# A change to a kernel

A Trainium2 kernel in Tile for eight cores. Each change is traced through the code before it is run; then its result is given, and at the end why.

## The inputs

From the reference program:

~~~python
kernel_name = 'mk_flamingo_gated_d1_seqx_r4_4456f3'
~~~

The reference program's inputs, by name, type and shape, before any split over the cores:

~~~text
x: bfloat16 [32, 112, 512]
ctx_512: bfloat16 [32, 375, 128]
g_xattn: bfloat16 [1]
g_ffn: bfloat16 [1]
L0_xattn_Wq: bfloat16 [2048, 512]
L0_xattn_w_kc_q: bfloat16 [16, 128, 384]
L0_xattn_w_kc_kv: bfloat16 [16, 128, 128]
L0_xattn_W_qr: bfloat16 [16, 384, 64]
L0_xattn_W_kr: bfloat16 [16, 128, 64]
L0_xattn_Wo: bfloat16 [512, 2048]
L0_ffn_w1: bfloat16 [2048, 512]
L0_ffn_w2: bfloat16 [512, 2048]
~~~

## The kernel

This version passes the check below.

~~~python
import contextlib
import numpy as np
import concourse.bass as bass
import concourse.tile as tile
from concourse import mybir
from concourse.libnrt import PhysicalAddress, get_dma_mask_from_physical, logical_to_physical_core_id
BF = mybir.dt.bfloat16
F32 = mybir.dt.float32
F16 = mybir.dt.float16
I16 = mybir.dt.int16
I32 = mybir.dt.int32
AF = mybir.ActivationFunctionType
ALU = mybir.AluOpType
AX = mybir.AxisListType
ALL = [list(range(8))]
C8 = ("core_a", "core_b", "hbm")
B, S, L, D, DC, H, CQ, R = 4, 112, 375, 512, 128, 16, 384, 64
T = B * S
HID = 2048
MAGIC = 1536.0
LAG = 4
SUM_LO, SUM_HI = 1e-25, 1e25
def input_shard_spec():
    return {
        "x": (C8, None, None),
        "ctx_512": (C8, None, None),
        "L0_xattn_Wq": (("core_a", "core_b"), "hbm"),
        "L0_xattn_w_kc_kv": (C8, None, None),
        "L0_xattn_W_qr": (C8, None, None),
        "L0_xattn_W_kr": (C8, None, None),
        "L0_xattn_Wo": (None, C8),
        "L0_ffn_w1": (C8, None),
        "L0_ffn_w2": (C8, None),
    }
def _tables():
    import ml_dtypes
    def rope(length, dim):
        inv = (1.0 / 10000.0 ** (np.arange(0, dim, 2, dtype=np.float32) / np.float32(dim))).astype(np.float32)
        f = np.arange(length, dtype=np.float32)[:, None] * inv[None, :]
        return np.repeat(np.sin(f), 2, -1), np.repeat(np.cos(f), 2, -1)
    sq, cq = rope(S, CQ)
    chunks = [np.arange(0, 128), np.r_[128:192, 320:384], np.arange(192, 320)]
    idx = np.arange(CQ)
    part = (idx + 192) % CQ
    sgn = np.where(idx < 192, 1.0, -1.0)
    sp = sq[:, part] * sgn[None, :]
    cos = np.stack([cq[:, c].T for c in chunks], 1)
    sin = np.stack([sp[:, c].T for c in chunks], 1)
    qt = np.stack([cos, sin], 1).astype(ml_dtypes.bfloat16)
    sk, ck = rope(L, DC)
    sks = sk * np.where(np.arange(DC) < 64, -1.0, 1.0)[None, :]
    kt = np.stack([ck.reshape(125, 3, DC), sks.reshape(125, 3, DC)], 1).astype(ml_dtypes.bfloat16)
    return qt, kt, np.eye(128).astype(ml_dtypes.bfloat16)
def kernel(tc, ins, outs):
    nc = tc.nc
    out = outs[0]
    qt_np, kt_np, id_np = _tables()
    qt_d = nc.inline_tensor(qt_np.reshape(128, -1), name="qrope_tab")
    kt_d = nc.inline_tensor(kt_np.reshape(125, -1), name="krope_tab")
    id_d = nc.inline_tensor(id_np, name="ident_tab")
    PS = bass.MemoryType.PSUM
    pid = nc.sync.partition_id()
    V, A, G, PE = nc.vector, nc.scalar, nc.gpsimd, nc.tensor
    with contextlib.ExitStack() as es:
        const = es.enter_context(tc.tile_pool(name="const", bufs=1))
        pA = es.enter_context(tc.tile_pool(name="psA", bufs=4, space=PS))
        pB = es.enter_context(tc.tile_pool(name="psB", bufs=2, space=PS))
        pC = es.enter_context(tc.tile_pool(name="psC", bufs=2, space=PS))
        def psA(shape, dt=F32):
            return pA.tile(shape, dt, name="pa_t", tag="a")
        def psB(shape, dt=F32):
            return pB.tile(shape, dt, name="pb_t", tag="b")
        def psC(shape, dt=F32):
            return pC.tile(shape, dt, name="pc_t", tag="c")
        exp_ = es.enter_context(tc.tile_pool(name="ex", bufs=3))
        pa_cm = tc.tile_pool(name="pa", bufs=1)
        pa = pa_cm.__enter__()
        pw_cm = tc.tile_pool(name="pwq", bufs=1)
        pwq = pw_cm.__enter__()
        dmy = const.tile([128, 2], F32, name="dmy")
        wz = const.tile([128, 512], BF, name="wz")
        def warm(n, cols=512):
            for _ in range(n):
                PE.matmul(psA([128, 512])[:, 0:cols], wz[:, 0:128], wz[:, 0:cols], start=True, stop=True)
        def ordered(*engines):
            return tc.manual_schedule(engines={getattr(mybir.EngineType, e) for e in engines})
        xt = const.tile([S, B, D], BF, name="xt")
        xv = ins["x"].rearrange("b p d -> p b d")
        nc.sync.dma_start(out=xt[:, 0:2], in_=xv[:, 0:2])
        A.dma_start(out=xt[:, 2:4], in_=xv[:, 2:4])
        wqs = pwq.tile([128, 4, 256], BF, name="wqs", tag="s0")
        A.dma_start(out=wqs[:], in_=ins["L0_xattn_Wq"].rearrange("(h p) d -> p h d", p=128))
        ident = const.tile([128, 128], BF, name="ident")
        nc.sync.dma_start(out=ident[:], in_=id_d[:, :])
        wqr = pa.tile([128, 6, R], BF, name="wqr")
        nc.sync.dma_start(out=wqr[:], in_=ins["L0_xattn_W_qr"].rearrange("h q r -> (h q) r").rearrange("(c p) r -> p c r", p=128))
        wkr = pa.tile([128, 2, R], BF, name="wkr")
        nc.sync.dma_start(out=wkr[:], in_=ins["L0_xattn_W_kr"].rearrange("h d r -> d h r"))
        wkq = [pa.tile([128, 4, CQ], BF, name=f"wkq{i}") for i in range(4)]
        wkqv = ins["L0_xattn_w_kc_q"].rearrange("(a p) k q -> p k a q", p=4)
        wkc = [pa.tile([128, 4, 2, 64], BF, name=f"wkc{i}") for i in range(4)]
        qtab = pa.tile([128, 2, 3, S], BF, name="qtab")
        ctx = pa.tile([125, B, 3, DC], BF, name="ctx")
        ktab = pa.tile([125, 2, 3, DC], BF, name="ktab")
        nc.sync.dma_start(out=wkq[0][:], in_=wkqv[0])
        nc.sync.dma_start(out=qtab[:].rearrange("p a b c -> p (a b c)"), in_=qt_d[:, :])
        nc.sync.dma_start(out=wkq[1][:], in_=wkqv[1])
        gx = const.tile([128, 2], BF, name="gx")
        nc.sync.dma_start(out=gx[:, 0:1], in_=ins["g_xattn"][:].partition_broadcast(128))
        nc.sync.dma_start(out=gx[:, 1:2], in_=ins["g_ffn"][:].partition_broadcast(128))
        late = []
        late.append(nc.sync.dma_start(out=wkq[2][:], in_=wkqv[2]))
        late.append(nc.sync.dma_start(out=wkq[3][:], in_=wkqv[3]))
        late.append(nc.sync.dma_start(out=ctx[:], in_=ins["ctx_512"].rearrange("b (p c) d -> p b c d", p=125)))
        late.append(nc.sync.dma_start(out=ktab[:].rearrange("p a b c -> p (a b c)"), in_=kt_d[:, :]))
        wo = pwq.tile([128, 4, 256], BF, name="wo", tag="s2")
        late.append(nc.sync.dma_start(out=wo[:], in_=ins["L0_xattn_Wo"].rearrange("(c p) k -> p c k", p=128)))
        wkv = pa.tile([128, 2, DC], BF, name="wkv")
        late.append(nc.sync.dma_start(out=wkv[:], in_=ins["L0_xattn_w_kc_kv"].rearrange("h k d -> k h d")))
        mhalf = const.tile([128, 4], F32, name="mhalf")
        ones = const.tile([128, 128], F32, name="ones")
        kvr = const.tile([125, B, 3, 130], BF, name="kvr")
        kvT = const.tile([128, B, 3, 125], BF, name="kvT")
        def gather(dst, src):
            with tc.collective(replica_groups=ALL, shared_outs=[dst], sems=1) as cc:
                (recv,) = cc.sems
                inc = cc.remote_dma_broadcast_einops(dst, src, remote_sem=recv, repeat="R p f -> S p R f")
                cc.wait_inc(recv, inc, acquire=[dst])
        wqT_mine = [pa.tile([128, 256], BF, name=f"wqTm{p}") for p in range(4)]
        wqT = [pa.tile([128, 8, 256], BF, name=f"wqT{p}") for p in range(4)]
        m_mine = pa.tile([128, 2, 3, DC], BF, name="m_mine")
        m_all = pa.tile([128, 8, 2 * 3 * DC], BF, name="m_all")
        m4 = m_all[:].rearrange("p r (a b c) -> p r a b c", a=2, b=3)
        mc = pa.tile([128, 8, 2, DC], BF, name="mc")
        mcv = mc[:].rearrange("p (r t) a c -> p t r a c", t=2)
        m4v = m4.rearrange("p (r t) a b c -> p t r a b c", t=2)
        st1 = pa.tile([S, B, 6], F32, name="st1")
        mv1 = pa.tile([S, B, 2], F32, name="mv1")
        rs1 = pa.tile([S, B], F32, name="rs1")
        xnT = pa.tile([128, 4, T], BF, name="xnT")
        wqrT = pa.tile([64, 2, CQ], BF, name="wqrT")
        wkrT = pa.tile([64, 2, DC], BF, name="wkrT")
        xn = [pa.tile([S, D], BF, name=f"xn{b}") for b in range(B)]
        def ln1(b):
            V.tensor_scalar(xn[b][:], xt[:, b, :], mv1[:, b, 0:1], rs1[:, b:b + 1], ALU.subtract, ALU.mult)
        def ln1_tr(b):
            pt = psC([128, 4, S], BF)
            for c in range(4):
                PE.transpose(pt[:, c, :], xn[b][:, c * 128:(c + 1) * 128], ident[:S, :S])
            (V.tensor_copy if b else A.copy)(xnT[:, :, b * S:(b + 1) * S], pt[:])
        def rstd(b):
            V.bn_aggr(mv1[:, b, :], st1[:, b, :])
            V.bn_aggr(mv1[:, b + 1, :], st1[:, b + 1, :])
            V.tensor_scalar(rs1[:, b:b + 2], mv1[:, b:b + 2, 1], 1e-5, None, ALU.add)
            G.tensor_tensor(rs1[:, b:b + 2], rs1[:, b:b + 2], mhalf[:S, 0:2], ALU.pow)
        def make_m(hh):
            pm = psB([128, 3, DC])
            rhs = wkrT[:, hh, :]
            PE.matmul(pm[:, 0, :], wqrT[:, hh, 0:128], rhs, start=True, stop=True)
            PE.matmul(pm[:, 2, :], wqrT[:, hh, 192:320], rhs, start=True, stop=True)
            for half in range(2):
                o = half * 64
                PE.matmul(pm[o:o + 64, 1, :], wqrT[:, hh, 128 + half * 192:192 + half * 192], rhs, start=True, stop=True)
            return A.copy(m_mine[:, hh, :, :], pm[:])
        def wkc_copy(i):
            G.tensor_copy(wkc[i][:], wkq[i][:].rearrange("p h (a b) -> p h a b", a=2)[:, :, :, 128:192])
        def swap_m(t):
            for half in range(2):
                o = 64 * half
                G.tensor_copy(mcv[o:o + 64, t], m4v[64 - o:128 - o, t, :, :, 1, :])
        srcs = [t[:] for t in wqT_mine] + [m_mine[:].rearrange("p a b c -> p (a b c)")]
        dsts = [t[:] for t in wqT] + [m_all[:]]
        ms = ordered("PE", "Activation", "DVE", "Pool")
        ms.__enter__()
        with tc.collective(replica_groups=ALL, shared_outs=dsts, sems=5) as cc:
            incs = {}
            def send(i):
                incs[i] = cc.remote_dma_broadcast_einops(dsts[i], srcs[i], remote_sem=cc.sems[i], repeat="R p f -> S p R f")
            cc.rebase()
            V.memset(wz[:], 0.0)
            G.memset(mhalf[:], -0.5)
            G.memset(ones[:], 1.0)
            G.memset(kvr[:, :, :, 128:130], 1.0)
            A.activation(dmy[:, 0:1], wz[:, 0:1], AF.Exp)
            warm(8)
            V.bn_stats(st1[:, 0, :], xt[:, 0, :])
            V.bn_stats(st1[:, 1, :], xt[:, 1, :])
            rstd(0)
            for p in range(4):
                pw = psC([128, 2, 128], BF)
                for c in range(2):
                    PE.transpose(pw[:, c, :], wqs[:, p, c * 128:(c + 1) * 128], ident[:])
                A.copy(wqT_mine[p][:], pw[:].rearrange("p a b -> p (a b)"))
            warm(2, 256)
            send(0)
            send(1)
            V.bn_stats(st1[:, 2, :], xt[:, 2, :])
            V.bn_stats(st1[:, 3, :], xt[:, 3, :])
            ln1(0)
            ln1(1)
            rstd(2)
            pq = psB([64, 2, CQ], BF)
            for hh in range(2):
                for c in range(3):
                    PE.transpose(pq[:, hh, c * 128:(c + 1) * 128], wqr[:, 3 * hh + c, :], ident[:])
            A.copy(wqrT[:], pq[:])
            pk = psB([64, 2, DC], BF)
            for hh in range(2):
                PE.transpose(pk[:, hh, :], wkr[:, hh, :], ident[:])
            A.copy(wkrT[:], pk[:])
            ln1_tr(0)
            ln1_tr(1)
            warm(2, 256)
            ln1(2)
            ln1(3)
            make_m(0)
            m_copy = make_m(1)
            ln1_tr(2)
            warm(2, 256)
            ln1_tr(3)
            warm(2, 256)
            send(2)
            wkc_copy(0)
            send(4)
            send(3)
            for i, d in enumerate(dsts):
                cc.wait_inc(cc.sems[i], incs[i], acquire=[d])
        for ins_ in late:
            tc.add_manual_dep(ins_.ins, m_copy.ins.name, mybir.DependencyInfo(mybir.DependencyClass.Sync, mybir.DependencyReason.DATA), reason="gathers first")
        wkc_copy(1)
        swap_m(0)
        swap_m(1)
        wkc_copy(2)
        wkc_copy(3)
        def kv_rope(b):
            t1 = pa.tile([125, 3, DC], BF, name="t1")
            t2 = pa.tile([125, 3, DC], BF, name="t2")
            V.tensor_tensor(t1[:], ctx[:, b], ktab[:, 0], ALU.mult)
            V.tensor_tensor(t2[:, :, 0:64], ctx[:, b, :, 64:128], ktab[:, 1, :, 0:64], ALU.mult)
            V.tensor_tensor(t2[:, :, 64:128], ctx[:, b, :, 0:64], ktab[:, 1, :, 64:128], ALU.mult)
            V.tensor_tensor(kvr[:, b, :, 0:128], t1[:], t2[:], ALU.add)
        def kv_tr(b):
            pt = psB([128, 3, 126], BF)
            for c in range(3):
                PE.transpose(pt[:, c, 0:125], kvr[:, b, c, 0:128], ident[:125, :125])
            A.copy(kvT[:, b], pt[:, :, 0:125])
        v_all = const.tile([128, 8, 2 * D], BF, name="v_all")
        f1_all = const.tile([128, 8, 1024], BF, name="f1_all")
        f2_all = const.tile([128, 8, 1024], BF, name="f2_all")
        woT = pa.tile([128, 2, D], BF, name="woT")
        def prep_v():
            pw = psB([128, 2, D], BF)
            for hh in range(2):
                for c in range(4):
                    PE.transpose(pw[:, hh, c * 128:(c + 1) * 128], wo[:, c, hh * 128:(hh + 1) * 128], ident[:])
            A.copy(woT[:], pw[:])
        def prep_v2():
            v_mine = pa.tile([128, 2, D], BF, name="v_mine")
            for hh in range(2):
                pv = psB([128, D])
                PE.matmul(pv[:], wkv[:, hh, :], woT[:, hh, :], start=True, stop=True)
                A.copy(v_mine[:, hh, :], pv[:])
            gather(v_all[:], v_mine[:].rearrange("p a b -> p (a b)"))
        qkT = const.tile([128, H, T], BF, name="qkT")
        rp_cm = tc.tile_pool(name="rp", bufs=3)
        rp = rp_cm.__enter__()
        qb_t, pc_t, ps_t, qh_t = {}, {}, {}, {}
        def st_q(h):
            p = psB([128, T])
            for c in range(4):
                PE.matmul(p[:], wqT[h % 4][:, 2 * (h // 4) + c // 2, (c % 2) * 128:(c % 2 + 1) * 128], xnT[:, c, :], start=c == 0, stop=c == 3)
            qh = qh_t[h] = rp.tile([128, T], BF, name="qh")
            A.copy(qh[:], p[:])
        def st_qb(h):
            qh = qh_t.pop(h)
            w, wc = wkq[h % 4], wkc[h % 4]
            qb = rp.tile([128, 3, B, S], BF, name="qb")
            for c, lhs in enumerate((w[:, h // 4, 0:128], wc[:, h // 4].rearrange("p a b -> p (a b)"), w[:, h // 4, 192:320])):
                p = psA([128, T])
                PE.matmul(p[:], lhs, qh[:], start=True, stop=True)
                A.copy(qb[:, c].rearrange("p b s -> p (b s)"), p[:])
            pc = pc_t[h] = rp.tile([128, 3, B, S], BF, name="pc", bufs=LAG + 2)
            ps = ps_t[h] = rp.tile([128, 3, B, S], BF, name="ps", bufs=LAG + 2)
            V.tensor_tensor(pc[:], qb[:], qtab[:, 0].unsqueeze(2).to_broadcast([128, 3, B, S]), ALU.mult)
            V.tensor_tensor(ps[:], qb[:], qtab[:, 1].unsqueeze(2).to_broadcast([128, 3, B, S]), ALU.mult)
            V.tensor_tensor(pc[:, 0], pc[:, 0], ps[:, 2], ALU.add)
            V.tensor_tensor(pc[:, 2], pc[:, 2], ps[:, 0], ALU.add)
        def st_qk(h, pos):
            pc, ps = pc_t.pop(h), ps_t.pop(h)
            p = psC([128, T])
            f2 = lambda ap: ap.rearrange("p b s -> p (b s)")
            ops = [(m4[:, h // 2, h % 2, 0, :], pc[:, 0]), (m4[:, h // 2, h % 2, 1, :], pc[:, 1]),
                   (mc[:, h // 2, h % 2, :], ps[:, 1]), (m4[:, h // 2, h % 2, 2, :], pc[:, 2])]
            for i, (w, r) in enumerate(ops):
                PE.matmul(p[:], w, f2(r), start=i == 0, stop=i == 3)
            A.copy(qkT[:, pos, :], p[:])
        ex_t, cn_t = {}, {}
        def at_scores(u):
            b, g = divmod(u, 4)
            ex = ex_t[u] = exp_.tile([125, 3, 448], BF, name="ex")
            for c in range(3):
                p = psA([128, 448])
                PE.matmul(p[:125], kvT[:, b, c, :], qkT[:, 4 * g:4 * g + 4, b * S:(b + 1) * S], start=True, stop=True)
                A.activation(ex[:, c, :], p[:125], AF.Exp)
        tg = const.tile([128, 2], F32, name="tg")
        order = [4 * a + p for p in range(4) for a in range(4)]
        for i in range(H + LAG + 1):
            if i < H:
                st_q(order[i])
            if 0 <= i - 1 < H:
                st_qb(order[i - 1])
            if 0 <= i - 1 - LAG:
                st_qk(order[i - 1 - LAG], i - 1 - LAG)
            if 5 <= i < 9:
                kv_rope(i - 5)
            if 8 <= i < 12:
                kv_tr(i - 8)
            if i == 12:
                prep_v()
            if i == 14:
                prep_v2()
            if i == 12:
                A.activation(tg[:], gx[:], AF.Tanh)
                A.activation(dmy[:, 0:1], ones[:, 0:1], AF.Exp)
            if i >= H + LAG - 1:
                at_scores(i - H - LAG + 1)
        ms.__exit__(None, None, None)
        rp_cm.__exit__(None, None, None)
        pw_cm.__exit__(None, None, None)
        pa_cm.__exit__(None, None, None)
        pc_ = es.enter_context(tc.tile_pool(name="pcl", bufs=1, reuse_waits="tile"))
        wk = es.enter_context(tc.tile_pool(name="wk", bufs=2, reuse_waits="tile"))
        ctxT = pc_.tile([128, H, T], BF, name="ctxT")
        x2 = pc_.tile([S, B, D], F32, name="x2")
        rec = pc_.tile([S, B, H], F32, name="rec")
        st2 = pc_.tile([S, B, 6], F32, name="st2")
        mv2 = pc_.tile([S, B, 2], F32, name="mv2")
        am = pc_.tile([S, B, 4], F32, name="am")
        xqT = pc_.tile([128, 4, T], BF, name="xqT")
        pf_cm = tc.tile_pool(name="pf", bufs=1, reuse_waits="tile")
        pf = pf_cm.__enter__()
        w1 = pf.tile([128, 2, D], BF, name="w1")
        nc.sync.dma_start(out=w1[:], in_=ins["L0_ffn_w1"].rearrange("(c p) d -> p c d", p=128))
        w2 = pf.tile([64, HID], BF, name="w2")
        nc.sync.dma_start(out=w2[:], in_=ins["L0_ffn_w2"][:, :])
        w1q = pf.tile([128, 2, D], BF, name="w1q")
        w2q = pf.tile([64, HID], BF, name="w2q")
        f1_mine = pf.tile([128, 1024], BF, name="f1_mine")
        f2_mine = pf.tile([128, 1024], BF, name="f2_mine")
        def wquant(src, dst, p, n):
            sc = pf.tile([128, 2], F32, name="wsc", bufs=2)
            q16 = pf.tile([128, HID], F16, name="wq16")
            A.activation(q16[:p, :n], src, AF.Abs, accum_out=sc[:p, 0:1])
            V.tensor_scalar(sc[:p, 0:1], sc[:p, 0:1], 1.0 / n, 1e-5, ALU.mult, ALU.max)
            V.reciprocal(sc[:p, 1:2], sc[:p, 0:1])
            V.tensor_scalar(q16[:p, :n], src, sc[:p, 1:2], MAGIC, ALU.mult, ALU.add)
            V.tensor_scalar(q16[:p, :n], q16[:p, :n], MAGIC, 1.0, ALU.subtract, ALU.min)
            V.tensor_scalar(dst, q16[:p, :n], -1.0, sc[:p, 0:1], ALU.max, ALU.mult)
        def prep_f1():
            pw = psB([128, 4, 256], BF)
            for c in range(2):
                for d in range(4):
                    PE.transpose(pw[:, d, c * 128:(c + 1) * 128], w1q[:, c, d * 128:(d + 1) * 128], ident[:])
            A.copy(f1_mine[:], pw[:].rearrange("p a b -> p (a b)"))
            gather(f1_all[:], f1_mine[:])
        def prep_f2():
            pw = psB([128, 16, 64], BF)
            for c in range(16):
                PE.transpose(pw[:, c, :], w2q[:, c * 128:(c + 1) * 128], ident[:64, :64])
            A.copy(f2_mine[:], pw[:].rearrange("p a b -> p (a b)"))
            gather(f2_all[:], f2_mine[:])
        def at_ctx(u):
            b, g = divmod(u, 4)
            ex = ex_t.pop(u)
            cn = cn_t[u] = wk.tile([S, 4, DC], BF, name="cn", bufs=3)
            for j in range(2):
                p = psB([S, 2, 130])
                for hh in range(2):
                    for c in range(3):
                        o = (2 * j + hh) * S
                        PE.matmul(p[:, hh, 0:129], ex[:, c, o:o + S], kvr[:, b, c, 0:129], start=c == 0, stop=c == 2)
                h0 = 4 * g + 2 * j
                r = rec[:, b, h0:h0 + 2].unsqueeze(2)
                V.reciprocal(r, p[:, :, 128:129])
                V.tensor_tensor(cn[:, 2 * j:2 * j + 2, :], p[:, :, 0:128], r.to_broadcast([S, 2, DC]), ALU.mult)
        def at_tr(u):
            b, g = divmod(u, 4)
            cn = cn_t.pop(u)
            pt = psC([128, 4, S], BF)
            for hh in range(4):
                PE.transpose(pt[:, hh, :], cn[:, hh, :], ident[:S, :S])
            V.tensor_copy(ctxT[:, 4 * g:4 * g + 4, b * S:(b + 1) * S], pt[:])
        def outproj(b, h0=0, h1=H):
            po = po_t[b] = psC([S, D]) if h0 == 0 else po_t[b]
            for i in range(h0, h1):
                h = order[i]
                PE.matmul(po[:], ctxT[:, i, b * S:(b + 1) * S], v_all[:, h // 2, (h % 2) * D:(h % 2 + 1) * D], start=i == 0, stop=i == H - 1)
            if h1 == H:
                V.scalar_tensor_tensor(x2[:, b, :], po_t.pop(b)[:], tg[:S, 0:1], xt[:, b, :], ALU.mult, ALU.add)
        def ln2(b):
            ln2_a(b)
            ln2_b(b)
        def ln2_a(b):
            ln2_stats(x2[:, b], st2[:, b], mv2[:, b], am[:, b])
        def ln2_b(b):
            ln2_quant(x2[:, b], mv2[:, b], am[:, b], xq[:, b])
        def ln2_math(xb, st, mv, a, q):
            ln2_stats(xb, st, mv, a)
            ln2_quant(xb, mv, a, q)
        def ln2_stats(xb, st, mv, a):
            V.bn_stats(st, xb)
            V.bn_aggr(mv, st)
            V.tensor_scalar(a[:, 2:3], mv[:, 1:2], 1e-5, None, ALU.add)
            G.tensor_tensor(a[:, 2:3], a[:, 2:3], mhalf[:S, 0:1], ALU.pow)
        def ln2_quant(xb, mv, a, q):
            xc = wk.tile([S, D], F32, name="xc")
            V.tensor_scalar(xc[:], xb, mv[:, 0:1], a[:, 2:3], ALU.subtract, ALU.mult)
            V.tensor_reduce(a[:, 0:1], xc[:], AX.X, ALU.max, apply_absolute_value=True)
            V.tensor_scalar(a[:, 0:1], a[:, 0:1], 1e-5, 1.0 / 127.0, ALU.max, ALU.mult)
            V.reciprocal(a[:, 1:2], a[:, 0:1])
            x16 = wk.tile([S, D], F16, name="x16")
            V.tensor_scalar(x16[:], xc[:], a[:, 1:2], MAGIC, ALU.mult, ALU.add)
            V.tensor_scalar(q, x16[:], MAGIC, a[:, 0:1], ALU.subtract, ALU.mult)
        def ln2_tr(b):
            pt = psB([128, 4, S], BF)
            for c in range(4):
                PE.transpose(pt[:, c, :], xq[:, b, c * 128:(c + 1) * 128], ident[:S, :S])
            A.copy(xqT[:, :, b * S:(b + 1) * S], pt[:])
        N2 = 2 * S
        mm_t, py_t = {}, {}
        def ffn1(hf, c0, c1):
            if hf not in mm_t:
                mm_t[hf] = wk.tile([128, 4, N2], I16, name="mxa")
            mxa = mm_t[hf]
            for cp in range(c0, c1):
                p = psA([128, 2, N2])
                w1v = f1_all[:, cp, :].rearrange("p (d n) -> p d n", d=4)
                for k in range(2):
                    for d in range(4):
                        PE.matmul(p[:, k, :], w1v[:, d, k * 128:(k + 1) * 128], xqT[:, d, hf * N2:(hf + 1) * N2], start=d == 0, stop=d == 3)
                g = gT[:, hf, 2 * cp:2 * cp + 2, :]
                A.activation(g, p[:], AF.Gelu_apprx_tanh)
                if cp % 2 == 1:
                    q = cp // 2
                    ab = mxa[:] if q == 0 else wk.tile([128, 4, N2], I16, name="ab")[:]
                    V.tensor_scalar(ab, gT[:, hf, 4 * q:4 * q + 4, :].bitcast(I16), 0x7FFF, None, ALU.bitwise_and)
                    if q > 0:
                        V.tensor_tensor(mxa[:].bitcast(BF), ab.bitcast(BF), mxa[:].bitcast(BF), ALU.max)
        def hq_max(hf):
            m = mm_t[hf][:].bitcast(BF)
            V.tensor_tensor(m[:, 0:2], m[:, 0:2], m[:, 2:4], ALU.max)
            V.tensor_tensor(m[:, 0], m[:, 0], m[:, 1], ALU.max)
        def hq_scale(hf):
            mxa = mm_t.pop(hf)[:].bitcast(BF)
            pmx = psB([S, 2, 128], BF)
            for j in range(2):
                PE.transpose(pmx[:, j, :], mxa[:, 0, j * S:(j + 1) * S], ident[:])
            hv = hs[:, 2 * hf:2 * hf + 2]
            V.tensor_reduce(hv[:, :, 0:1], pmx[:], AX.X, ALU.max)
            V.tensor_scalar(hv[:, :, 1:2], hv[:, :, 0:1], 1e-5, 1.0 / 127.0, ALU.max, ALU.mult)
            V.reciprocal(hv[:, :, 2:3], hv[:, :, 1:2])
            dg_t[hf] = []
            for j in range(2):
                dg = wk.tile([S, S], F32, name="dg")
                V.tensor_scalar(dg[:], ident[:S, :S], hs[:, 2 * hf + j, 2:3], None, ALU.mult)
                dg_t[hf].append(dg)
            V.tensor_scalar(hv[:, :, 1:2], hv[:, :, 1:2], tg[:S, 1:2], None, ALU.mult)
        def hq_quant(hf):
            pbc = psB([128, N2])
            for j in range(2):
                PE.matmul(pbc[:, j * S:(j + 1) * S], ones[:S, :], dg_t[hf][j][:], start=True, stop=True)
            for q in range(4):
                hq = wk.tile([128, 4, N2], I16, name="hq", bufs=3)
                V.tensor_tensor(hq[:], gT[:, hf, 4 * q:4 * q + 4], pbc[:].unsqueeze(1).to_broadcast([128, 4, N2]), ALU.mult)
                A.copy(hqb[:, hf, 4 * q:4 * q + 4], hq[:])
        def ffn2(i, c0=0, c1=16):
            b, n0, n = pieces[i]
            r0, r1 = n0 // 64, (n0 + n) // 64
            py = py_t[i] = psC([S, 8, 64]) if c0 == 0 else py_t[i]
            hf, o = b // 2, (b % 2) * S
            for c in range(c0, c1):
                PE.matmul(py[:, 0:r1 - r0], hqb[:, hf, c, o:o + S], f2_all[:, r0:r1, c * 64:(c + 1) * 64], start=c == 0, stop=c == 15)
            if c1 == 16:
                V.scalar_tensor_tensor(yp[i][:], py[:, 0:r1 - r0].rearrange("p a b -> p (a b)"), hs[:, b, 1:2], x2[:, b, n0:n0 + n], ALU.mult, ALU.add)
        po_t = {}
        NU = 16
        xq = pc_.tile([S, B, D], BF, name="xq")
        fl = pc_.tile([S, 4], F32, name="fl")
        bad_f = pc_.tile([1, 2], F32, name="bad_f")
        bad = pc_.tile([1, 1], I32, name="bad")
        ms = tc.manual_schedule(engines={mybir.EngineType.PE})
        ms.__enter__()
        for u in range(NU):
            if u + 2 < NU:
                at_scores(u + 2)
            elif u + 2 == NU:
                A.activation(dmy[:S, 1:2], rec[:, 3, 4:5], AF.Gelu_apprx_tanh)
            at_ctx(u)
            if u >= 1:
                at_tr(u - 1)
            if u in (1, 2):
                wquant(w1[:, u - 1, :], w1q[:, u - 1, :], 128, D)
            if u == 4:
                prep_f1()
                wquant(w2[:], w2q[:], 64, HID)
            if u == 10:
                prep_f2()
            if u >= 2 and u < NU - 1:
                b, g = divmod(u - 2, 4)
                outproj(b, 4 * g, 4 * g + 4)
                if g == 3 and b < 2:
                    ln2(b)
            if u in (8, 12):
                ln2_tr(u // 4 - 2)
            if u == 10:
                pf_cm.__exit__(None, None, None)
                ff = es.enter_context(tc.tile_pool(name="ff", bufs=1, reuse_waits="tile"))
                gT = ff.tile([128, 2, 16, 2 * S], BF, name="gT")
                hqb = ff.tile([128, 2, 16, 2 * S], BF, name="hqb")
                hs = ff.tile([S, B, 3], F32, name="hs")
                pieces = [(0, 0, D), (1, 0, D), (2, 0, D), (3, 0, 256), (3, 256, 256)]
                yp = [ff.tile([S, n], BF, name=f"yp{i}") for i, (_, _, n) in enumerate(pieces)]
                yall = [ff.tile([S, 8, n], BF, name=f"yall{i}") for i, (_, _, n) in enumerate(pieces)]
            if u == 12:
                ms2 = ordered("DVE")
                ms2.__enter__()
            if u == NU - 2:
                ln2_a(2)
        ffn1(0, 0, 1)
        outproj(3, 4, 8)
        ln2_b(2)
        ffn1(0, 1, 2)
        outproj(3, 8, 12)
        at_tr(15)
        rv = rec[:].rearrange("p b h -> p (b h)")
        V.tensor_reduce(fl[:, 0:1], rv, AX.X, ALU.max)
        V.tensor_reduce(fl[:, 1:2], rv, AX.X, ALU.min)
        V.tensor_scalar(fl[:, 2:3], fl[:, 0:1], 1.0 / SUM_LO, None, ALU.is_gt)
        V.tensor_scalar(fl[:, 3:4], fl[:, 1:2], 1.0 / SUM_HI, None, ALU.is_lt)
        ffn1(0, 2, 3)
        outproj(3, 12, 16)
        pf_ = psB([128, 2])
        PE.matmul(pf_[0:1, :], ones[:S, 0:1], fl[:, 2:4], start=True, stop=True)
        ln2_a(3)
        V.tensor_copy(bad_f[:], pf_[0:1, :])
        V.tensor_tensor(bad[:], bad_f[:, 0:1], bad_f[:, 1:2], ALU.add)
        ffn1(0, 3, 4)
        ln2_b(3)
        ffn1(0, 4, 6)
        ln2_tr(2)
        ffn1(0, 6, 8)
        ln2_tr(3)
        ms2.__exit__(None, None, None)
        ms.__exit__(None, None, None)
        engines = (mybir.EngineType.PE, mybir.EngineType.DVE, mybir.EngineType.Activation, mybir.EngineType.Pool, mybir.EngineType.SP)
        badv = nc.values_load(bad[0:1, 0:1], engines, min_val=0, max_val=2 * S)
        with tc.If(badv > 0):
            with tc.For_i(0, H) as h:
                for b in range(B):
                    ps_ = psA([128, 3, 125])
                    PE.matmul(ps_[:S], qkT[:, bass.ds(h, 1), b * S:(b + 1) * S].rearrange("p a s -> p (a s)"), kvT[:, b], start=True, stop=True)
                    mx_ = wk.tile([S, 4], F32, name="mx_")
                    V.tensor_reduce(mx_[:, 0:1], ps_[:S].rearrange("p a b -> p (a b)"), AX.X, ALU.max, negate=True)
                    pp = wk.tile([S, 3, 126], BF, name="pp")
                    A.activation(pp[:, :, 0:125], ps_[:S], AF.Exp, bias=mx_[:, 0:1], accum_out=mx_[:, 1:2])
                    V.reciprocal(mx_[:, 2:3], mx_[:, 1:2])
                    V.tensor_scalar(pp[:, :, 0:125], pp[:, :, 0:125], mx_[:, 2:3], None, ALU.mult)
                    pt = psB([128, 3, S], BF)
                    for c in range(3):
                        PE.transpose(pt[:125, c, :], pp[:, c, 0:125], ident[:S, :S])
                    ppT = wk.tile([125, 3, S], BF, name="ppT")
                    V.tensor_copy(ppT[:], pt[:125])
                    px = psB([128, S])
                    for c in range(3):
                        PE.matmul(px[:], kvr[:, b, c, 0:128], ppT[:, c, :], start=c == 0, stop=c == 2)
                    V.tensor_copy(ctxT[:, bass.ds(h, 1), b * S:(b + 1) * S].rearrange("p a s -> p (a s)"), px[:])
            with tc.For_i(0, B) as b:
                one = lambda t: t[:, bass.ds(b, 1)].rearrange("p a n -> p (a n)")
                cv = ctxT[:].rearrange("p h (b s) -> p h b s", b=B)
                po = psC([S, D])
                for i in range(H):
                    h = order[i]
                    PE.matmul(po[:], cv[:, i, bass.ds(b, 1)].rearrange("p a s -> p (a s)"), v_all[:, h // 2, (h % 2) * D:(h % 2 + 1) * D], start=i == 0, stop=i == H - 1)
                xb, stb, mvb, amb, xqb = one(x2), one(st2), one(mv2), one(am), one(xq)
                V.scalar_tensor_tensor(xb, po[:], tg[:S, 0:1], one(xt), ALU.mult, ALU.add)
                ln2_math(xb, stb, mvb, amb, xqb)
                pt = psB([128, 4, S], BF)
                for c in range(4):
                    PE.transpose(pt[:, c, :], xqb[:, c * 128:(c + 1) * 128], ident[:S, :S])
                A.copy(xqT[:].rearrange("p c (b s) -> p c b s", b=B)[:, :, bass.ds(b, 1)].rearrange("p c a s -> p c (a s)"), pt[:])
            mxa = mm_t[0]
            V.memset(mxa[:], 0)
            with tc.For_i(0, 8) as cp:
                w1v = f1_all[:, bass.ds(cp, 1), :].rearrange("p a (d n) -> p (a d) n", d=4)
                g = gT[:, 0].rearrange("p (c k) n -> p c k n", k=2)[:, bass.ds(cp, 1)].rearrange("p a k n -> p (a k) n")
                p = psA([128, 2, N2])
                for k in range(2):
                    for d in range(4):
                        PE.matmul(p[:, k, :], w1v[:, d, k * 128:(k + 1) * 128], xqT[:, d, 0:N2], start=d == 0, stop=d == 3)
                A.activation(g, p[:], AF.Gelu_apprx_tanh)
                ab = wk.tile([128, 4, N2], I16, name="ab")
                V.tensor_scalar(ab[:, 0:2], g.bitcast(I16), 0x7FFF, None, ALU.bitwise_and)
                V.tensor_tensor(mxa[:, 0:2].bitcast(BF), ab[:, 0:2].bitcast(BF), mxa[:, 0:2].bitcast(BF), ALU.max)
        dg_t = {}
        with ordered("PE", "DVE"):
            hq_max(0)
            ffn1(1, 0, 3)
            hq_scale(0)
            ffn1(1, 3, 5)
            hq_quant(0)
            ffn1(1, 5, 8)
            hq_max(1)
            ffn2(0, 0, 13)
            hq_scale(1)
            ffn2(0, 13, 16)
            ffn2(1, 0, 6)
            hq_quant(1)
            ffn2(1, 6, 16)
            for i in range(2, len(pieces)):
                ffn2(i)
        with tc.collective(replica_groups=ALL, shared_outs=[t[:] for t in yall], sems=len(pieces)) as cc:
            for arm in tc.SwitchCoreId([mybir.EngineType.Pool], n=128):
                rank = arm.logical % 8
                phys = [logical_to_physical_core_id(arm.logical - rank + r, arm.node_id_4, trn_type="TRN2") for r in range(8)]
                dst = PhysicalAddress.from_phys(phys[0])
                if rank:
                    for i in range(len(pieces)):
                        cc.remote_dma(yall[i][:, rank, :], yp[i][:], remote_sem=cc.sems[i], pid=dst.pnc, routing_id=dst.rid,
                                      dma_engine_mask=get_dma_mask_from_physical(phys[rank], phys[0]))
                else:
                    cc.wait_entry_barrier(synchronizes=[])
                    for i in range(len(pieces)):
                        inc = sum(bin(get_dma_mask_from_physical(phys[r], phys[0])).count("1") for r in range(1, 8))
                        cc.wait_inc(cc.sems[i], inc, acquire=[yall[i][:]])
        with tc.If(pid == 0):
            ov = out.rearrange("(r b) p d -> b p r d", b=B)
            for i, (b, n0, n) in enumerate(pieces):
                nc.sync.dma_start(out=ov[b][:, 0, n0:n0 + n], in_=yp[i][:])
                nc.sync.dma_start(out=ov[b][:, 1:8, n0:n0 + n], in_=yall[i][:, 1:8, :])
~~~

## The check

Each version is built for the chip and then run in the instruction-level simulator with its race detector on. The run must end, and the outputs must be finite and agree with the reference within bounds. A version can fail by a data race, a semaphore race, a deadlock, NaN or inf, wrong values, a read of memory that it has not written, or a refusal by the build. The simulator fills memory that was never written with NaN and refuses most reads of bytes that still belong to an earlier tile. Tile gives a tile its slot at its first write; tiles of one tag take their slots in the order in which the code first writes them, while other ready work may be reordered; a deadlock over slots is found when the kernel is built. The race detector takes semaphore waits and drains, with what follows from them, as order. Queue order serves between TensorE's matmuls and transposes, except in the row-tile case below; on another engine it does not order a compute instruction's write after an earlier compute instruction's read, whatever the distance. It also counts as data races, when nothing orders them, two engines on one PSUM bank and 32-partition quadrant, reads included; two matmuls from different row tiles of one tiling mode into one bank and quadrant; and two Pool instructions in which different Q7 cores both read or both write the same 16 partitions, the cores being counted from each operand's start partition. A wait on an engine's compute instruction covers its earlier compute instructions. Most reads of SBUF or PSUM bytes last written under another tensor's name are refused, padding included.

## Change 1, to the kernel above

~~~diff
--- before.py
+++ after.py
@@ -401,25 +401,24 @@
             ln2_a(b)
             ln2_b(b)
         def ln2_a(b):
-            ln2_stats(x2[:, b], st2[:, b], mv2[:, b], am[:, b])
+            xc = xc_t[b] = wk.tile([S, D], F32, name="xc")
+            ln2_stats(x2[:, b], st2[:, b], mv2[:, b], am[:, b], xc[:])
         def ln2_b(b):
-            ln2_quant(x2[:, b], mv2[:, b], am[:, b], xq[:, b])
-        def ln2_math(xb, st, mv, a, q):
-            ln2_stats(xb, st, mv, a)
-            ln2_quant(xb, mv, a, q)
-        def ln2_stats(xb, st, mv, a):
+            ln2_quant(xc_t.pop(b)[:], am[:, b], xq[:, b])
+        def ln2_stats(xb, st, mv, a, xc):
             V.bn_stats(st, xb)
             V.bn_aggr(mv, st)
             V.tensor_scalar(a[:, 2:3], mv[:, 1:2], 1e-5, None, ALU.add)
             G.tensor_tensor(a[:, 2:3], a[:, 2:3], mhalf[:S, 0:1], ALU.pow)
-        def ln2_quant(xb, mv, a, q):
-            xc = wk.tile([S, D], F32, name="xc")
-            V.tensor_scalar(xc[:], xb, mv[:, 0:1], a[:, 2:3], ALU.subtract, ALU.mult)
-            V.tensor_reduce(a[:, 0:1], xc[:], AX.X, ALU.max, apply_absolute_value=True)
+            V.tensor_scalar(xc, xb, mv[:, 0:1], None, ALU.subtract)
+            V.tensor_reduce(a[:, 0:1], xc, AX.X, ALU.max, apply_absolute_value=True)
+        def ln2_quant(xc, a, q):
+            V.tensor_tensor(a[:, 0:1], a[:, 0:1], a[:, 2:3], ALU.mult)
             V.tensor_scalar(a[:, 0:1], a[:, 0:1], 1e-5, 1.0 / 127.0, ALU.max, ALU.mult)
             V.reciprocal(a[:, 1:2], a[:, 0:1])
+            V.tensor_tensor(a[:, 1:2], a[:, 1:2], a[:, 2:3], ALU.mult)
             x16 = wk.tile([S, D], F16, name="x16")
-            V.tensor_scalar(x16[:], xc[:], a[:, 1:2], MAGIC, ALU.mult, ALU.add)
+            V.tensor_scalar(x16[:], xc, a[:, 1:2], MAGIC, ALU.mult, ALU.add)
             V.tensor_scalar(q, x16[:], MAGIC, a[:, 0:1], ALU.subtract, ALU.mult)
         def ln2_tr(b):
             pt = psB([128, 4, S], BF)
@@ -428,24 +427,27 @@
             A.copy(xqT[:, :, b * S:(b + 1) * S], pt[:])
         N2 = 2 * S
         mm_t, py_t = {}, {}
-        def ffn1(hf, c0, c1):
+        def ffn1_mm(hf, cp, p):
+            w1v = f1_all[:, cp, :].rearrange("p (d n) -> p d n", d=4)
+            for k in range(2):
+                for d in range(4):
+                    PE.matmul(p[:, k, :], w1v[:, d, k * 128:(k + 1) * 128], xqT[:, d, hf * N2:(hf + 1) * N2], start=d == 0, stop=d == 3)
+        def ffn1_act(hf, cp, p):
             if hf not in mm_t:
                 mm_t[hf] = wk.tile([128, 4, N2], I16, name="mxa")
             mxa = mm_t[hf]
+            A.activation(gT[:, hf, 2 * cp:2 * cp + 2, :], p[:], AF.Gelu_apprx_tanh)
+            if cp % 2 == 1:
+                q = cp // 2
+                ab = mxa[:] if q == 0 else wk.tile([128, 4, N2], I16, name="ab")[:]
+                V.tensor_scalar(ab, gT[:, hf, 4 * q:4 * q + 4, :].bitcast(I16), 0x7FFF, None, ALU.bitwise_and)
+                if q > 0:
+                    V.tensor_tensor(mxa[:].bitcast(BF), ab.bitcast(BF), mxa[:].bitcast(BF), ALU.max)
+        def ffn1(hf, c0, c1):
             for cp in range(c0, c1):
                 p = psA([128, 2, N2])
-                w1v = f1_all[:, cp, :].rearrange("p (d n) -> p d n", d=4)
-                for k in range(2):
-                    for d in range(4):
-                        PE.matmul(p[:, k, :], w1v[:, d, k * 128:(k + 1) * 128], xqT[:, d, hf * N2:(hf + 1) * N2], start=d == 0, stop=d == 3)
-                g = gT[:, hf, 2 * cp:2 * cp + 2, :]
-                A.activation(g, p[:], AF.Gelu_apprx_tanh)
-                if cp % 2 == 1:
-                    q = cp // 2
-                    ab = mxa[:] if q == 0 else wk.tile([128, 4, N2], I16, name="ab")[:]
-                    V.tensor_scalar(ab, gT[:, hf, 4 * q:4 * q + 4, :].bitcast(I16), 0x7FFF, None, ALU.bitwise_and)
-                    if q > 0:
-                        V.tensor_tensor(mxa[:].bitcast(BF), ab.bitcast(BF), mxa[:].bitcast(BF), ALU.max)
+                ffn1_mm(hf, cp, p)
+                ffn1_act(hf, cp, p)
         def hq_max(hf):
             m = mm_t[hf][:].bitcast(BF)
             V.tensor_tensor(m[:, 0:2], m[:, 0:2], m[:, 2:4], ALU.max)
@@ -482,7 +484,7 @@
                 PE.matmul(py[:, 0:r1 - r0], hqb[:, hf, c, o:o + S], f2_all[:, r0:r1, c * 64:(c + 1) * 64], start=c == 0, stop=c == 15)
             if c1 == 16:
                 V.scalar_tensor_tensor(yp[i][:], py[:, 0:r1 - r0].rearrange("p a b -> p (a b)"), hs[:, b, 1:2], x2[:, b, n0:n0 + n], ALU.mult, ALU.add)
-        po_t = {}
+        po_t, xc_t = {}, {}
         NU = 16
         xq = pc_.tile([S, B, D], BF, name="xq")
         fl = pc_.tile([S, 4], F32, name="fl")
@@ -526,10 +528,8 @@
                 ms2.__enter__()
             if u == NU - 2:
                 ln2_a(2)
-        ffn1(0, 0, 1)
         outproj(3, 4, 8)
         ln2_b(2)
-        ffn1(0, 1, 2)
         outproj(3, 8, 12)
         at_tr(15)
         rv = rec[:].rearrange("p b h -> p (b h)")
@@ -537,19 +537,22 @@
         V.tensor_reduce(fl[:, 1:2], rv, AX.X, ALU.min)
         V.tensor_scalar(fl[:, 2:3], fl[:, 0:1], 1.0 / SUM_LO, None, ALU.is_gt)
         V.tensor_scalar(fl[:, 3:4], fl[:, 1:2], 1.0 / SUM_HI, None, ALU.is_lt)
-        ffn1(0, 2, 3)
+        ffn1(0, 0, 1)
         outproj(3, 12, 16)
         pf_ = psB([128, 2])
         PE.matmul(pf_[0:1, :], ones[:S, 0:1], fl[:, 2:4], start=True, stop=True)
         ln2_a(3)
         V.tensor_copy(bad_f[:], pf_[0:1, :])
         V.tensor_tensor(bad[:], bad_f[:, 0:1], bad_f[:, 1:2], ALU.add)
-        ffn1(0, 3, 4)
+        ffn1(0, 1, 2)
         ln2_b(3)
+        ffn1(0, 2, 4)
+        ln2_tr(2)
         ffn1(0, 4, 6)
-        ln2_tr(2)
-        ffn1(0, 6, 8)
         ln2_tr(3)
+        p67 = {cp: psA([128, 2, N2]) for cp in (6, 7)}
+        for cp in (6, 7):
+            ffn1_mm(0, cp, p67[cp])
         ms2.__exit__(None, None, None)
         ms.__exit__(None, None, None)
         engines = (mybir.EngineType.PE, mybir.EngineType.DVE, mybir.EngineType.Activation, mybir.EngineType.Pool, mybir.EngineType.SP)
@@ -557,7 +560,7 @@
         with tc.If(badv > 0):
             with tc.For_i(0, H) as h:
                 for b in range(B):
-                    ps_ = psA([128, 3, 125])
+                    ps_ = psC([128, 3, 125])
                     PE.matmul(ps_[:S], qkT[:, bass.ds(h, 1), b * S:(b + 1) * S].rearrange("p a s -> p (a s)"), kvT[:, b], start=True, stop=True)
                     mx_ = wk.tile([S, 4], F32, name="mx_")
                     V.tensor_reduce(mx_[:, 0:1], ps_[:S].rearrange("p a b -> p (a b)"), AX.X, ALU.max, negate=True)
@@ -583,14 +586,16 @@
                     PE.matmul(po[:], cv[:, i, bass.ds(b, 1)].rearrange("p a s -> p (a s)"), v_all[:, h // 2, (h % 2) * D:(h % 2 + 1) * D], start=i == 0, stop=i == H - 1)
                 xb, stb, mvb, amb, xqb = one(x2), one(st2), one(mv2), one(am), one(xq)
                 V.scalar_tensor_tensor(xb, po[:], tg[:S, 0:1], one(xt), ALU.mult, ALU.add)
-                ln2_math(xb, stb, mvb, amb, xqb)
+                xc = wk.tile([S, D], F32, name="xc")
+                ln2_stats(xb, stb, mvb, amb, xc[:])
+                ln2_quant(xc[:], amb, xqb)
                 pt = psB([128, 4, S], BF)
                 for c in range(4):
                     PE.transpose(pt[:, c, :], xqb[:, c * 128:(c + 1) * 128], ident[:S, :S])
                 A.copy(xqT[:].rearrange("p c (b s) -> p c b s", b=B)[:, :, bass.ds(b, 1)].rearrange("p c a s -> p c (a s)"), pt[:])
             mxa = mm_t[0]
             V.memset(mxa[:], 0)
-            with tc.For_i(0, 8) as cp:
+            with tc.For_i(0, 6) as cp:
                 w1v = f1_all[:, bass.ds(cp, 1), :].rearrange("p a (d n) -> p (a d) n", d=4)
                 g = gT[:, 0].rearrange("p (c k) n -> p c k n", k=2)[:, bass.ds(cp, 1)].rearrange("p a k n -> p (a k) n")
                 p = psA([128, 2, N2])
@@ -601,8 +606,12 @@
                 ab = wk.tile([128, 4, N2], I16, name="ab")
                 V.tensor_scalar(ab[:, 0:2], g.bitcast(I16), 0x7FFF, None, ALU.bitwise_and)
                 V.tensor_tensor(mxa[:, 0:2].bitcast(BF), ab[:, 0:2].bitcast(BF), mxa[:, 0:2].bitcast(BF), ALU.max)
+            for cp in (6, 7):
+                ffn1_mm(0, cp, p67[cp])
         dg_t = {}
         with ordered("PE", "DVE"):
+            for cp in (6, 7):
+                ffn1_act(0, cp, p67[cp])
             hq_max(0)
             ffn1(1, 0, 3)
             hq_scale(0)
~~~

### Trace

1. The hunks, in order.
 - `ln2_a/ln2_b/ln2_stats/ln2_quant`: the f32 `xc` tile (tag `xc` of `wk`, two slots) is now created in the statistics half and kept in `xc_t`. Centring and the absolute maximum move there, and the scaling by rstd moves to `[S,1]` columns of `am`.
 - `ffn1` splits into `ffn1_mm` (PE) and `ffn1_act` (Gelu, `mxa`, `ab`).
 - `po_t, xc_t` are both created.
 - Tail: the `ffn1(0, ...)` pieces move, `ln2_tr(2)` and `ln2_tr(3)` move, and `p67` keeps two psA banks for cp 6 and 7 past the `If`.
 - Fallback: `ps_` goes from tag `a` to tag `c`, `ln2_math` is inlined, the loop runs `For_i(0, 6)`, and `ffn1_mm` rewrites `p67`.
 - After the `If`, `ffn1_act(0, 6)` and `ffn1_act(0, 7)` run.

2. Is the arithmetic still the same? Before: xc = (x−m)·r, A = max|xc|, s = max(A,1e-5)/127, x16 = xc/s + 1536, q = (x16−1536)·s. Now xc = x−m and column 0 holds max|x−m|. `V.tensor_tensor(a[:, 0:1], a[:, 0:1], a[:, 2:3], ALU.mult)` turns it into A, because r is positive. Then s is formed in column 0, 1/s in column 1, and the second multiply makes column 1 r/s. x16 = (x−m)·r/s + 1536 and q uses column 0 = s. The values agree except for f32 rounding, which can move only an element near a rounding tie.

3. Who writes `am` before each read? Column 2 is written by `V.tensor_scalar(a[:, 2:3], ...)` and then by Pool's `pow`. Columns 0 and 1 are written by DVE only. The new `tensor_reduce` into column 0 may run beside Pool's `pow`, but those are different bytes. The first use of column 2 afterwards is the multiply in `ln2_quant`, a read after Pool's write, and Tile records that edge and emits its semaphore. The `[S,1]` operands are f32 in SBUF starting at partition 0, so no two inputs start in different quadrants. `V.tensor_scalar(xc, xb, mv[:, 0:1], None, ALU.subtract)` has the one-operation form that `rstd` already uses.

4. Can the longer-lived `xc` starve its two slots? First writes come in the order b = 0, 1, 2, 3. `ln2(0)` and `ln2(1)` create and consume theirs at once. `ln2_a(2)` at u = 14 takes the slot of b = 0, whose last reader was the x16 operation of `ln2_b(0)`. `ln2_b(2)` comes in the tail before `ln2_a(3)`, which takes the slot of b = 1, long finished. At most one `xc` is unconsumed at a time. Inside the fallback one tile is made and consumed per trip, after `xc_t` has been emptied by `pop(3)`. Size and tag are unchanged, so space is too.

5. Does the in-order DVE stream meet the in-order PE stream in a cycle? From u = 12 DVE is ordered. The tail PE order is: outproj(3,4..8), outproj(3,8..12), the at_tr(15) transposes, cp 0, outproj(3,12..16), pf_, cp 1, cp 2, cp 3, ln2_tr(2), cp 4, cp 5, ln2_tr(3), cp 6, cp 7.
 The DVE order is: ln2_b(2), the ctxT copy, the flag operations, x2[3], ln2_a(3), bad_f and bad, mxa for cp 1, ln2_b(3), ab for cp 3, ab for cp 5. x2[3] needs outproj(3,12..16), which needs only the ctxT copy before it. bad_f needs pf_, which precedes cp 1. The ln2_tr(3) transposes need ln2_b(3), which needs no PE work after cp 1. Every edge points backwards in both lists.

6. Are the moved reads of `xqT` fed? Half 0 uses columns 0..223, that is b = 0 and 1, copied by `ln2_tr` at u = 8 and 12, all before cp 0. ln2_tr(2) and ln2_tr(3) write columns 224..447, which half 1 reads after the `If`. Their psB tiles rotate over two slots behind pf_, which bad_f releases.

7. psA slots with `p67` held. One tile is 2·224·4 = 1792 bytes, one bank, and there are four slots. cp 0..3 take four, cp 4 and 5 reuse those of cp 0 and 1 after their Gelus, and cp 6 and 7 those of cp 2 and 3. The Gelus depend on nothing later, and Activation is not put in order here. Inside the `If`, each trip of `For_i(0, 6)` needs one psA tile; two slots remain once the Gelus of cp 4 and 5 are done. Those Gelus write `gT`, which the fallback writes again, so they precede it.
 After the `If`, ffn1(1,0,3) wants three tiles while `p67` still holds two. The third waits for the Gelu of cp 6, which waits only on matmuls already issued. DVE starts with the cp 7 `ab` work, which needs that pair of Gelus and no half-1 matmul. No slot cycle arises.

8. psC in the fallback: `ps_` is 3·125·4 = 1500 bytes, one bank. The two psC slots were last held by po for b = 3 and by the at_tr(15) tile, both evacuated in the tail. Each `ps_` is read by `tensor_reduce` and Exp and released; `po` in the second loop comes after. Two slots suffice for four trips of b.

9. Is `p67` complete on both paths? When `badv` is 0, cp 6 and 7 keep the matmuls made before the `If`. When positive, the second loop rewrites `xqT`, then `ffn1_mm(0, cp, p67[cp])` overwrites both tiles. For each k the d = 0 matmul has `start=True`. The k = 1 start clears the written bits of the bank, but the Trainium skill's PSUM page says data is kept, and k = 0 is already complete. The second write is to the same tile, so its name stands. The Gelu after the `If` reads a tile that PE wrote in or before it; Tile orders that access, as it does `gT` and `mxa`, which are also carried through the block.

10. Does `mxa` hold the right maximum? Normal path: cp 1 writes all four rows, then cp 3 and 5 are folded in, and cp 7 after the `If`. Fallback: `memset` 0, trips 0..5 fold two rows each into rows 0:2, and rows 2:4 stay 0. cp 7 then folds rows 12..15 of `gT` into all four rows, and `hq_max(0)` comes after that in DVE order. Values are absolute bits, so 0 is neutral. `mm_t[0]` exists before the fallback, since cp 0 created it. The `ab` tile for q = 3 takes a slot of tag `ab` whose readers are done.

11. PSUM conflicts: the `p67` banks are touched by PE and later Activation only, and Tile serialises the pair. In the fallback the psA trips use other banks. All these matmuls span 128 rows, so different row tiles do not occur.

12. Weighing: no fault was found. The riskiest new access is the Gelu of `p67` after a conditional rewrite, closed by the unconditional `ffn1_mm` before the `If` and by Tile's dependency on the same tile. The remaining doubt is how the builder carries a PSUM slot through the conditional loops. The forecast is that it passes.

Verdict before the run: it passes the check (chance of passing: 82 in 100).

### Result

The version passed the check.

## Why change 1 passed

A near version deadlocked:

~~~text
concourse.bass_interp.DeadlockException: Deadlock detected!
Tile pa_t_1810 (needed by I-1798, BassTileLoopBlock from kernel.py::561) is waiting for a slot of tag 'a' of pool 'psA' (bufs=4); only 2 of that tag's slots are held (by pa_t_1763, pa_t_1764), but this control-flow block can't start until as many are free as its body uses.
If the tiles on a line above must be live at the same time, raise bufs= for their tag or give some of them another tag.
Core 0 deadlocked waiting for tile slot pa_t_1810 (space=PSUM, bytes=262144, tag=Some("a_psA_100")) in instruction I-1798
[cut]
~~~

From that version to this one:

~~~diff
--- before.py
+++ after.py
@@ -561,5 +561,5 @@
             with tc.For_i(0, H) as h:
                 for b in range(B):
-                    ps_ = psA([128, 3, 125])
+                    ps_ = psC([128, 3, 125])
                     PE.matmul(ps_[:S], qkT[:, bass.ds(h, 1), b * S:(b + 1) * S].rearrange("p a s -> p (a s)"), kvT[:, b], start=True, stop=True)
                     mx_ = wk.tile([S, 4], F32, name="mx_")
~~~

The near version broke on slot supply while `p67` is held. `p67 = {cp: psA([128, 2, N2]) for cp in (6, 7)}` keeps two of the four slots of tag `a` live across `with tc.If(badv > 0):`, because `ffn1_act(0, cp, p67[cp])` reads them only after it. As the message puts it, this control-flow block, the `For_i(0, H)` loop, can't start until as many slots of tag `a` are free as its body uses.

In the near version `ps_ = psA([128, 3, 125])` stands inside `for b in range(B):`, four unrolled tiles in the body of `For_i(0, H)`. The message shows two held, by pa_t_1763 and pa_t_1764. They are the two `p67` tiles, the only tiles of tag `a` made before the block and read after it. Two are then free, the body uses more than that, and I-1798 waits for ever: the holders are released only by Gelus after the block.

Here `ps_ = psC([128, 3, 125])` leaves that loop with no tile of tag `a`. The psC slots can both come free: `po` of b = 3 is evacuated by `scalar_tensor_tensor`, the `at_tr(15)` tile by `tensor_copy`. The only new tile of tag `a` that the fallback still makes is `p = psA([128, 2, N2])` in `For_i(0, 6)`, one tile against two free slots. In the kernel before the change nothing held psA across the block.

On a chip. No chip run of this version is shown, and a pass in the simulator leaves that open.

The trace in hindsight. The forecast was right. Steps 7 and 8 decided it: two psA slots remain, the last fallback loop needs one, and both psC slots are evacuated before `ps_` uses them. The steps count tiles trip by trip, however, and miss the rule in the message that a block can't start until as many slots are free as its body uses; so they never say why `ps_` had to leave tag `a`. Step 12 names the Gelu of `p67` as riskiest, while the near version broke on slots. The pass settles step 12's open doubt about carrying a PSUM slot through the conditional loops, for this code as built. No printed run shows that the fallback branch was taken.

To carry over. When a change keeps PSUM tiles live across a control-flow block, count for the block as a whole, and for each loop in it, how many slots of that tag its unrolled body uses for new tiles, and compare that with the slots left free before the block starts.
